# A change to a kernel

A Trainium2 kernel in raw Bass. Each change is traced through the code before it is run; then its result is given, and at the end why.

## The inputs

The reference program's inputs, by name, type and shape:

~~~text
x: float32 [8, 512, 256]
ctx_1024: float32 [8, 1024, 256]
mask_BxSxS2_bk1: bool [8, 512, 1024]
L0_xattn_Wq: float32 [256, 256]
L0_xattn_bq: float32 [256]
L0_xattn_Wk: float32 [256, 256]
L0_xattn_bk: float32 [256]
L0_xattn_Wv: float32 [256, 256]
L0_xattn_bv: float32 [256]
L0_xattn_Wo: float32 [256, 256]
L0_xattn_bo: float32 [256]
L0_ffn_Ws1: float32 [256, 1024]
L0_ffn_bs1: float32 [1024]
L0_ffn_Ws2: float32 [512, 256]
L0_ffn_bs2: float32 [256]
L0_ffn_We1: float32 [12, 256, 1536]
L0_ffn_be1: float32 [12, 1536]
L0_ffn_We2: float32 [12, 768, 256]
L0_ffn_be2: float32 [12, 256]
L0_ffn_Wr: float32 [256, 12]
L0_ffn_br: float32 [12]
~~~

## The kernel

This version passes the check below. Parts that the changes do not touch are left out, as marked.

~~~python
import concourse.bass as bass
from concourse import mybir
from contextlib import ExitStack
FP32, FP16, BF16 = mybir.dt.float32, mybir.dt.float16, mybir.dt.bfloat16
I32, U32, U8 = mybir.dt.int32, mybir.dt.uint32, mybir.dt.uint8
ALU, ACT, AX = mybir.AluOpType, mybir.ActivationFunctionType, mybir.AxisListType
P = 128
B, TQ, TK, D = 8, 512, 1024, 256
H, DH = 16, 16
LEFT = 2
QT = TQ // P
DT = D // P
N = B * TQ
NT = N // P
KC = 256
# ... lines 16 to 18 left out
E, HS, HR = 12, 512, 768
TAU = 1.5
DX = D + 5
# ... lines 22 to 25 left out
class Path:
# ... lines 27 to 29 left out
    def __init__(self, nc, ctx, name, chunks, buffers, masked, before=None):
# ... lines 31 to 33 left out
        self.per = dict(
            x_loaded=16, ctx_loaded=16 * c, res_loaded=16, mask_loaded=16, mask_ready=1,
# ... lines 36 to 44 left out
        if before is None:
            self.passed = ctx.enter_context(nc.semaphore(f"{name}_passed"))
            self.sem = {n: ctx.enter_context(nc.semaphore(f"{name}_{n}")) for n in self.per}
# ... lines 48 to 53 left out
    def start_ahead(self, eng):
        for n, s in self.sem.items():
            if self.ahead[n]:
                eng.sem_inc(s, self.ahead[n])
    def until(self, eng, name, count, alone=False):
        if isinstance(count, int) and count <= 0:
            return
        eng.wait_ge(self.sem[name], count + self.ahead[name])
        if alone and not isinstance(count, int):
            eng.sem_inc(self.passed, 1)
    def of(self, name, b, k):
        return b * self.per[name] + k
MISC = dict(oX3=1, cT=0, xT0=1, xT1=0, onT0=1, onT1=0, oX0=1, K=0, Q0=1, Q1=0, O0=1, O1=0,
            mT=1, oX1=0, oX2=1, V=0, x2T0=1, x2T1=0, R=1, rank=1, odd=0)
def attention(nc, path, io, keep, scratch):
    ctx = ExitStack()
    C, NB, general = path.nc_, path.buffers, path.masked
    sem, until, of, sem_per = path.sem, path.until, path.of, path.per
    def sb(name, shape, dt):
        return ctx.enter_context(nc.sbuf_tensor(f"{path.name}_{name}", shape, dt))
# ... lines 74 to 93 left out
    V = [sb(f"V{u}", [P, 2, H, 32], FP32) for u in range(nk)]
# ... lines 95 to 102 left out
        on = qf[:].rearrange("p o (u d) -> p (o u) d", d=D)
    else:
        on = sb("on", [P, QT, D], FP32)[:]
# ... lines 106 to 139 left out
    psM = [ctx.enter_context(nc.psum_tensor(f"{path.name}_psM{i}", [P, 512], FP32)) for i in range(2)]
# ... lines 141 to 171 left out
    def _(sp):
        def until_sp(name, count):
            until(sp, name, count, alone=True)
        def load_x(b):
            until_sp("xn_ready", of("xn_ready", b, 0))
            sp.dma_start(xbuf[:], x_v[b]).then_inc(sem["x_loaded"], 16)
# ... lines 178 to 205 left out
        def stack_k(b, u, i):
            until_sp("kstk_w", of("kstk_w", b, 32 * (i + 1)))
            until_sp("st_mm", of("st_mm", b - NB + 1, 0))
            for j in range(2):
# ... lines 210 to 213 left out
                if not general:
                    r = 64 * j + 49
                    row = scratch["kmask"][bass.ds(b, 1), path.chunks[i] * KC:(path.chunks[i] + 1) * KC]
                    sp.dma_start(Kz[kv(u, i)][r:r + MASK_ROWS, :, j, :],
                                 row.unsqueeze(1).to_broadcast([MASK_ROWS, NPAIR, KC])).then_inc(sem["kz_loaded"], 16)
# ... lines 219 to 237 left out
        def save_xn2(b):
            until_sp("xn2_ready", of("xn2_ready", b, 1))
            sp.dma_start(keep["xn2"][:, bass.ds(b * QT, QT), 0:D], xn2[:, :, 0:D]).then_inc(sem["xn2_saved"], 16)
# ... lines 241 to 553 left out
    def _(act):
        def high(what, dst, b, after, done, n=DT):
            for dt in range(n):
                until(act, after, of(after, b, dt + 1))
                nc.scalar.activation(dst[:, dt, :], psM[MISC[f"{what}{dt}"]][:], ACT.Copy).then_inc(sem[done], 1)
# ... lines 559 to 561 left out
        def cT_high(b, i):
            until(act, "v_mm", of("v_mm", b, i))
            until(act, "cT_mm", of("cT_mm", b, i + 1))
            nc.scalar.activation(cTh[:].rearrange("p a k -> p (a k)"), psM[MISC["cT"]][:], ACT.Copy).then_inc(sem["cTh"], 1)
        def q_high(b):
            until(act, "qstk_w", of("qstk_w", b, 0))
            for o in range(DT):
                until(act, "qf", of("qf", b, o + 1))
                nc.scalar.activation(qh[:, o, :], qf[:, o, :], ACT.Copy).then_inc(sem["qh"], 1)
        def k_high(b, i):
            until(act, "kstk_w", of("kstk_w", b, 32 * i))
            until(act, "kf", of("kf", b, i + 1))
            nc.scalar.activation(kh[:].rearrange("p a k -> p (a k)"), kf[:].rearrange("p a k -> p (a k)"),
                                 ACT.Copy).then_inc(sem["kh"], 1)
        def max_T(b):
            until(act, "m_rows", of("m_rows", b, 0))
            until(act, "mT_mm", of("mT_mm", b, 1))
            nc.scalar.activation(mT16[:], psM[MISC["mT"]][0:H, :], ACT.Copy).then_inc(sem["mT_ready"], 1)
        def exps(b, k, these=range(4)):
# ... lines 581 to 586 left out
        def out_T(b, g):
            until(act, "oX_mm", of("oX_mm", b, g - 1))
            until(act, "pv_mm", of("pv_mm", b, 2 * C * (g + 1)))
            nc.scalar.activation(oT[:, g % 2, :], psV[g % 2][:], ACT.Copy).then_inc(sem["oT_ready"], 1)
# ... lines 591 to 651 left out
    def _(dve):
# ... lines 653 to 663 left out
        def moments(b, src, st, mom, link):
            for t in range(QT):
                ins = nc.vector.bn_stats(st[:, t, :], src[:, t, :])
            ins.then_inc(sem[link], 1)
            until(dve, link, of(link, b, 1), alone=True)
            for t in range(QT):
                ins = nc.vector.bn_aggr(mom[:, t, :], st[:, t, :])
            ins.then_inc(sem[link], 1)
        def normalise(src, mom, rs, dst):
            for t in range(QT):
                ins = nc.vector.tensor_scalar(dst[:, t, 0:D], src[:, t, :], mom[:, t, 0:1], rs[:, t:t + 1],
# ... lines 675 to 690 left out
        def q_bias(b):
            for o in range(DT):
                until(dve, "ql", of("ql", b - 1, o + 1))
                until(dve, "q_mm", of("q_mm", b, o + 1))
                nc.vector.tensor_scalar(qf[:, o, :], psM[MISC[f"Q{o}"]][:], keep["bqk"][:, o:o + 1], DH ** -0.5,
                                        ALU.add, ALU.mult).then_inc(sem["qf"], 1)
        def k_bias(b, i):
            until(dve, "kl", of("kl", b, i))
            until(dve, "k_mm", of("k_mm", b, i + 1))
            for o in range(DT):
                ins = nc.vector.tensor_scalar(kf[:, o, :], psM[MISC["K"]][:, o * KC:(o + 1) * KC],
                                              keep["bqk"][:, 2 + o:3 + o], None, ALU.add)
            ins.then_inc(sem["kf"], 1)
        def v_bias(b, u, i):
            until(dve, "pv_mm", of("pv_mm", b - NB + 1, 0))
            until(dve, "v_mm", of("v_mm", b, i + 1))
            for t in range(2):
                ins = nc.vector.tensor_tensor(V[kv(u, i)][:, t, :, 0:DH],
                                              psM[MISC["V"]][:, t * D:(t + 1) * D].rearrange("p (h r) -> p h r", h=H),
                                              keep["bv"][:].rearrange("p (h r) -> p h r", h=H), ALU.add)
            ins.then_inc(sem["v_ready"], 1)
# ... lines 712 to 742 left out
        def residual(b):
            until(dve, "res_ready", of("res_ready", b, 1))
            for k in range(2):
                until(dve, "o_mm", of("o_mm", b, k + 1))
                dst = xres[:, 2 * k:2 * k + 2, :].rearrange("p t d -> p (t d)")
                nc.vector.tensor_tensor(dst, psM[MISC[f"O{k}"]][:], dst, ALU.add).then_inc(sem["x1_done"], 1)
# ... lines 749 to 761 left out
        def route(b):
            until(dve, "r_mm", of("r_mm", b, 1))
            until(dve, "rt_link", of("rt_link", b, 0))
            nc.vector.tensor_tensor(lg[:], psM[MISC["R"]][:, 0:QT * E].rearrange("p (t e) -> p t e", t=QT),
                                    keep["br"][:].unsqueeze(1).to_broadcast([P, QT, E]), ALU.add).then_inc(sem["rt_link"], 1)
            until(dve, "rt_link", of("rt_link", b, 1), alone=True)
            for t in range(QT):
                ins = nc.vector.max(top[:, t, :], lg[:, t, :])
            ins.then_inc(sem["rt_link"], 1)
            until(dve, "rt_link", of("rt_link", b, 2), alone=True)
            for t in range(QT):
                ins = nc.vector.max_index(topi[:, t, :], top[:, t, :], lg[:, t, :])
            ins.then_inc(sem["rt_link"], 1)
            until(dve, "rt_link", of("rt_link", b, 3))
            nc.vector.tensor_copy(keep["topf"][:, bass.ds(b * QT, QT), :], topi[:, :, 0:2]).then_inc(sem["rt_link"], 1)
            nc.vector.tensor_tensor(keep["gap"][:, bass.ds(b * QT, QT)], top[:, :, 1], top[:, :, 0], ALU.subtract)
            until(dve, "rt_link", of("rt_link", b, 4))
            for k in range(2):
                ins = nc.vector.tensor_tensor(keep["pick"][:, k, bass.ds(b * QT, QT), :],
                                              keep["iota_e"][:].unsqueeze(1).to_broadcast([P, QT, E]),
                                              keep["topf"][:, bass.ds(b * QT, QT), k:k + 1].to_broadcast([P, QT, E]), ALU.is_equal)
            ins.then_inc(sem["rt_link"], 1)
            until(dve, "rt_link", of("rt_link", b, 5))
            until(dve, "rank_mm", of("rank_mm", b, 0))
            nc.vector.tensor_tensor(picks[:], keep["pick"][:, 0, bass.ds(b * QT, QT), :],
                                    keep["pick"][:, 1, bass.ds(b * QT, QT), :], ALU.add).then_inc(sem["picks_ready"], 1)
        def places(b):
# ... lines 789 to 796 left out
            for k in range(2):
                ins = nc.vector.tensor_tensor(picked[:, k, :, :], place[:], keep["pick"][:, k, bass.ds(b * QT, QT), :], ALU.mult)
            ins.then_inc(sem["place_link"], 1)
            until(dve, "place_link", of("place_link", b, 3))
            nc.vector.tensor_reduce(posf[:].rearrange("p k t -> p (k t)"), picked[:].rearrange("p k t e -> p (k t) e"),
                                    AX.X, ALU.add).then_inc(sem["place_link"], 1)
            until(dve, "place_link", of("place_link", b, 4))
            nc.vector.tensor_copy(keep["row"][:, :, bass.ds(b * QT, QT)], posf[:])
# ... lines 805 to 924 left out
    def _(pool):
        def rstd_of(b, mom, link, rs, done, half):
            until(pool, link, of(link, b, 2))
            until(pool, done, of(done, b, 0), alone=True)
            nc.gpsimd.tensor_scalar(rs[:], mom[:, :, 1], EPS, None, ALU.add).then_inc(sem[half], 1)
# ... lines 930 to 941 left out
        def res_bias(b):
            until(pool, "res_loaded", of("res_loaded", b, 16))
            for t in range(QT):
                ins = nc.gpsimd.tensor_tensor(xres[:, t, :], xres[:, t, :], keep["bo"][:], ALU.add)
            ins.then_inc(sem["res_ready"], 1)
        def keep_x1(b):
            until(pool, "x1_done", of("x1_done", b, 2))
            for t in range(QT):
                ins = nc.gpsimd.tensor_tensor(keep["acc"][:, bass.ds(b * QT + t, 1), :].rearrange("p o d -> p (o d)"),
                                              xres[:, t, :], keep["bs2"][:], ALU.add)
            ins.then_inc(sem["acc_done"], 1)
# ... lines 953 to 960 left out
        def meta(b):
# ... lines 962 to 965 left out
            nc.gpsimd.tensor_scalar(mix[0][:], ratios[:], 1.0, None, ALU.add).then_inc(sem["meta_link"], 1)
# ... lines 967 to 969 left out
            nc.gpsimd.tensor_tensor(mix[2][:], ratios[:], mix[1][:], ALU.mult).then_inc(sem["meta"], 1)
            until(pool, "meta", of("meta", b, 1), alone=True)
            nc.gpsimd.tensor_copy(xn2[:, :, D + 1], mix[2][:])
            nc.gpsimd.tensor_tensor(xn2[:, :, D + 2], mix[1][:], mix[2][:], ALU.subtract).then_inc(sem["meta"], 1)
# ... lines 974 to 977 left out
        def sum_words(b):
            until(pool, "words_loaded", of("words_loaded", b, 32))
            nc.gpsimd.tensor_tensor(sums[:], words[:, 0, :], words[:, 1, :], ALU.add).then_inc(sem["summed"], 1)
            for t in range(2, QT):
                until(pool, "summed", of("summed", b, t - 1))
                nc.gpsimd.tensor_tensor(sums[:], sums[:], words[:, t, :], ALU.add).then_inc(sem["summed"], 1)
# ... lines 984 to 992 left out
        for tile in V:
            nc.gpsimd.memset(tile[:, :, :, DH + 1:32], 0.0)
            ins = nc.gpsimd.memset(tile[:, :, :, DH:DH + 1], 1.0)
        ins.then_inc(sem["cleared"], 1)
# ... lines 997 to 1038 left out
def setup(nc, ctx, io, keep, scratch, path_list):
    inner = ExitStack()
    def sb(name, shape, dt):
        return inner.enter_context(nc.sbuf_tensor(f"setup_{name}", shape, dt))
    def sem(name):
        return ctx.enter_context(nc.semaphore(f"setup_{name}"))
# ... lines 1045 to 1050 left out
    rows = sb("rows", [DH, 1024], FP16)
# ... lines 1052 to 1058 left out
    def _(sp):
        for i, w in enumerate(names):
            sp.dma_start(raw[i][:], io[w].rearrange("(o p) d -> p o d", p=P)).then_inc(loaded, 16)
        sp.dma_start(raw_r[:], io["Wr"].rearrange("(t p) e -> p t e", p=P)).then_inc(small, 16)
        sp.dma_start(mask_row[:], io["mask"][:, 0, :]).then_inc(small, 16)
        for i, v in enumerate(("bq", "bk")):
            sp.dma_start(raw_b[2 * i:2 * i + 2, :], io[v].rearrange("(o p) -> o p", p=P)).then_inc(small, 16)
        for v in ("bv", "bo", "bs2", "br"):
            sp.dma_start(keep[v][:], io[v].partition_broadcast(P)).then_inc(small, 16)
# ... lines 1068 to 1070 left out
        sp.dma_start(scratch["q_rows"], rows[:, 0:512]).then_inc(stored, 16)
        sp.dma_start(scratch["k_rows"], rows[:, 512:512 + KC]).then_inc(stored, 16)
# ... lines 1073 to 1077 left out
    def _(pool):
        nc.gpsimd.memset(rows[:, 0:512], 1.0)
        nc.gpsimd.memset(rows[:, 512:1024], 0.0).then_inc(link, 1)
        pool.wait_ge(link, 1)
        nc.gpsimd.memset(rows[0:1, 0:512], 0.0)
        nc.gpsimd.memset(rows[0:1, 512:512 + KC], 1.0).then_inc(consts, 1)
# ... lines 1084 to 1096 left out
        nc.gpsimd.tensor_copy(keep["iota_e"][:], keep["iota_i"][:])
# ... lines 1098 to 1118 left out
    def _(act):
        for i, w in enumerate(names):
            act.wait_ge(w_mm, i + 1)
            nc.scalar.activation(keep[f"{w}h"][:].rearrange("p a d -> p (a d)"), psA[i % 2][:], ACT.Copy).then_inc(w_high, 1)
# ... lines 1123 to 1125 left out
        nc.scalar.activation(keep["Wrh"][:], raw_r[:], ACT.Copy).then_inc(w_high, 1)
# ... lines 1127 to 1137 left out
def keep_tensors(nc, ctx):
    def sb(name, shape, dt):
        return ctx.enter_context(nc.sbuf_tensor(name, shape, dt))
    keep = {}
# ... lines 1142 to 1146 left out
        keep[v] = sb(v, [P, n], FP32)
# ... lines 1148 to 1154 left out
    keep["row"] = sb("row", [P, 2, NT], FP32)
    keep["iota_i"] = sb("iota_i", [P, E], I32)
    keep["iota_e"] = sb("iota_e", [P, E], FP32)
# ... lines 1158 to 1165 left out
    keep["pick"] = sb("pick", [P, 2, NT, E], FP16)
    return keep
def scratch_tensors(nc):
    def dram(name, shape, dt):
        return nc.dram_tensor(name, shape, dt).ap()
    return dict(qstk=dram("qstk", [2, D, TQ], FP16), kstk=dram("kstk", [2, D, KC], FP16),
                xs=dram("expert_in", [X_ROWS, DX], FP32),
                max_rows=dram("max_rows", [H, TQ], FP16), kmask=dram("kmask_rows", [B, TK], FP16), q_rows=dram("q_rows", [DH, TQ], FP16),
                k_rows=dram("k_rows", [DH, KC], FP16), zero_row=dram("zero_row", [1, NPAIR, TQ], FP16))
NB = 256
NBT = NB // P
NBLK = (2 * N + E * (NB - 1)) // NB
REGION = N + NB
X_ROWS = E * REGION + NB
FEW = 4
SH_PAIRS, EX_PAIRS = HS // P, HR // P
W1COLS, WCOLS = DT * 2 * HR, DT * 2 * HR + EX_PAIRS * D
PIECES = 2 * EX_PAIRS
PIECE = WCOLS // PIECES
class Stage:
    def __init__(self, nc, ctx, name, pairs):
# ... lines 1187 to 1193 stand in the diff
    start_ahead, until, of = Path.start_ahead, Path.until, Path.of
def feed_forward(nc, io, keep, scratch, shared, expert):
    ctx = ExitStack()
    def sb(name, shape, dt):
        return ctx.enter_context(nc.sbuf_tensor(f"ff_{name}", shape, dt))
    def semaphore(name):
        return ctx.enter_context(nc.semaphore(f"ff_{name}"))
    counts = sb("counts", [P, E], FP32)
    counts_i = sb("counts_i", [P, E], I32)
    blocks_i = sb("blocks_i", [P, E], I32)
    blocks = sb("blocks", [P, E], FP32)
    ones_e = sb("ones_e", [P, E], FP32)
    cum = sb("cum", [P, E], FP32)
    first = sb("first", [P, E], FP32)
    first_i = sb("first_i", [P, E + 1], I32)
    ends_i = sb("ends_i", [P, E], I32)
    beyond = sb("beyond", [P, E], FP32)
    number_i = sb("number_i", [P, NBLK + 1], I32)
    number = sb("number", [P, NBLK + 1], FP32)
    past = sb("past", [P, NBLK + 1, E], FP32)
    start = sb("start", [P, NBLK + 1], FP32)
    start_i = sb("start_i", [P, NBLK + 1], I32)
    last_pos = sb("last_pos", [P, 2, LEFT * QT], I32)
    chosen = sb("chosen", [P, 2, E], FP16)
    unchosen = sb("unchosen", [P, 2, E], FP32)
    before_it = sb("before_it", [P, 2, E], FP32)
# ... lines 1220 to 1226 stand in the diff
    zeros = sb("zeros", [P, NBT, DX], FP32)
    b_raw = sb("b_raw", [P, 3, P], FP32)
    b1T = sb("b1T", [P, 2 * EX_PAIRS * E], FP32)
    bs1T = sb("bs1T", [P, 2 * SH_PAIRS], FP32)
    st = [sb(f"st{u}", [P, WCOLS], FP32) for u in range(2)]
    raw_s1 = st[1][:, 0:DT * 2 * HS].rearrange("p (t f) -> p t f", t=DT)
    raw_s2 = st[1][:, DT * 2 * HS:DT * 2 * HS + SH_PAIRS * D].rearrange("p (t d) -> p t d", t=SH_PAIRS)
# ... lines 1234 to 1244 stand in the diff
    actf = sb("actf", [P, 2, NB], FP32)
    acth = sb("acth", [P, EX_PAIRS, NB], FP16)
    actl = sb("actl", [P, EX_PAIRS, NB], FP16)
    ysb = sb("ysb", [P, NBT, D], FP32)
    ysc = sb("ysc", [P, NBT, D], FP32)
    rowmeta = sb("rowmeta", [P, NBT, DX - D], FP32)
    eq = sb("eq", [P, NBT], FP32)
    taken = sb("taken", [P, 1 + NBT], FP32)
    filled = sb("filled", [P, NBT], FP32)
    wrow = sb("wrow", [P, NBT], FP32)
    trow = sb("trow", [P, NBT], I32)
    e_now = sb("e_now", [P, 1], FP32)
    def bank(name):
        return ctx.enter_context(nc.psum_tensor(f"ff_{name}", [P, 512], FP32))
    psH = [bank(f"psH{i}") for i in range(4)]
    psY = [bank(f"psY{i}") for i in range(2)]
    psX = bank("psX")
    psB = bank("psB")
    b_loaded, b_mm, b_ready = semaphore("b_loaded"), semaphore("b_mm"), semaphore("b_ready")
    link, cleared, zeroed = semaphore("link"), semaphore("cleared"), semaphore("zeroed")
    scattered, last_ready = semaphore("scattered"), semaphore("last_ready")
    table_ready, ratio_ready = semaphore("table_ready"), semaphore("ratio_ready")
    meta_link, free_mm, free_link, spare_ready = (semaphore(n) for n in ("meta_link", "free_mm", "free_link", "spare_ready"))
# ... lines 1268 to 1274 stand in the diff
    out_rows = io["out"].rearrange("b t d -> (b t) d")
    out_v = io["out"].rearrange("b (t p) d -> p (b t) d", p=P)
    def of(stage, name, m, k=0):
        return stage.of(name, m, k)
    def table(eng, which, e, most):
        return eng.value_load(which[0:1, bass.ds(e, 1)], min_val=0, max_val=most)
    def experts(eng, before, body, piece=None):
        eng.wait_ge(table_ready, 1)
        def one(half, u, n, at, last):
            e = half * 2 + u
            if before:
# ... lines 1286 to 1292 stand in the diff
                lead = PIECES // EX_PAIRS
                with eng.Fori(0, lead) as t:
                    def beside(j):
                        piece(e + 1, half + (1 + u), 1 - u, at, t * EX_PAIRS + j, j == 0)
                    own(t, beside)
                    with eng.If(t >= n):
                        for j in range(EX_PAIRS):
                            beside(j)
# ... lines 1301 to 1308 stand in the diff
            for u in range(2):
                one(half, u, sizes[u], firsts[u], last)
        with eng.Fori(0, E // 2 - 1) as half:
            both(half, False)
        both(E // 2 - 1, True)
    def shared_blocks(eng, body, lo, hi):
        if lo < hi - 1:
            with eng.Fori(lo, hi - 1) as m:
                body(m, True)
        body(hi - 1, False)
    shared_parts = [(s1[0][:, dt, :], s1[1][:, dt, :], raw_s1[:, dt, :]) for dt in range(DT)]
    shared_parts += [(s2[0][:], s2[1][:], raw_s2)]
    block = ctx.enter_context(nc.Block())
    @block.sync
    def _(sp):
        sp.dma_start(raw_s1, io["Ws1"].rearrange("(t p) f -> p t f", p=P)).then_inc(s_loaded, 16)
        sp.dma_start(raw_s2, io["Ws2"].rearrange("(t p) d -> p t d", p=P)).then_inc(s_loaded, 16)
        def until(stage, name, count):
            stage.until(sp, name, count, alone=True)
        def load_shared(m):
            until(shared, "xT_mm", of(shared, "xT_mm", m))
            sp.dma_start(xrow[shared][:], keep["xn2"][:, bass.ds(m * NBT, NBT), 0:D]).then_inc(shared.sem["x_loaded"], 16)
        load_shared(0)
        sp.dma_start(b_raw[0:72, 0, :], io["be1"].rearrange("e (t p) -> (e t) p", p=P)[0:72, :]).then_inc(b_loaded, 16)
# ... lines 1333 to 1338 stand in the diff
            until(shared, "y_ready", of(shared, "y_ready", m, 1))
            rows = bass.ds(m * NBT, NBT)
            sp.dma_start(out_v[:, rows, :], keep["acc"][:, rows, :]).then_inc(stored, 16)
        def zeros_after(e):
            rows = bass.ds(table(sp, ends_i, e, X_ROWS - NB), NB)
            sp.dma_start(xs[rows, :].rearrange("(j p) d -> p j d", p=P), zeros[:]).then_inc(zeroed, 16)
        with sp.Fori(0, 2) as m:
            load_shared(m + 2)
            store_out(m)
        with sp.Fori(0, E) as m:
            load_shared(m + 4)
            store_out(m + 2)
            zeros_after(m)
        sp.dma_start(xs[E * REGION:, :].rearrange("(j p) d -> p j d", p=P), zeros[:]).then_inc(zeroed, 16)
        sp.wait_ge(scattered, 2 * LEFT * QT * 16)
# ... lines 1354 to 1367 stand in the diff
        def wait_alone(sem, count):
            pool.wait_ge(sem, count)
            if not isinstance(count, int):
                pool.sem_inc(alone, 1)
        nc.gpsimd.memset(ones_e[:], 1.0)
        nc.gpsimd.iota(iota_f[:], pattern=[[1, P]], base=0, channel_multiplier=0)
        nc.gpsimd.memset(zeros[:, :, 0:D + 4], 0.0)
        nc.gpsimd.memset(zeros[:, :, D + 4:DX], 1.0)
        nc.gpsimd.iota(number_i[:], pattern=[[1, NBLK + 1]], base=0, channel_multiplier=0).then_inc(cleared, 1)
        pool.wait_ge(last_ready, 1)
        pool.wait_ge(ratio_ready, 1)
        now = slice(NT - LEFT * QT, NT)
        last = keep["xn2"][:, now, :]
        nc.gpsimd.memset(last[:, :, D + 4:DX], 0.0)
        nc.gpsimd.tensor_copy(last[:, :, D], keep["topf"][:, now, 0])
        nc.gpsimd.tensor_copy(last[:, :, D + 3], keep["tok"][:, now])
        nc.gpsimd.tensor_scalar(mix[0][:], ratio[:], 1.0, None, ALU.add).then_inc(meta_link, 1)
# ... lines 1385 to 1388 left out
        pool.wait_ge(meta_link, 3)
        nc.gpsimd.tensor_copy(last[:, :, D + 1], mix[2][:])
        nc.gpsimd.tensor_tensor(last[:, :, D + 2], mix[1][:], mix[2][:], ALU.subtract).then_inc(meta_link, 1)
        pool.wait_ge(meta_link, 4)
        for t in range(LEFT * QT):
            for k in range(2):
                pool.indirect_dma_start(out=xs[:, :], in_=keep["xn2"][:, NT - LEFT * QT + t, :], in_offset=None,
                                        out_offset=bass.IndirectOffsetOnAxis(ap=last_pos[:, k, t:t + 1], axis=0),
                                        bounds_check=X_ROWS - 1).then_inc(scattered, 16)
        def load_weights(e, u):
            pool.dma_start(st[u][:, 0:W1COLS].rearrange("p (t f) -> p t f", t=DT),
# ... lines 1400 to 1430 stand in the diff
                expert.until(pool, "t_link", of(expert, "t_link", n, 2 * j + 1), alone=True)
                nc.gpsimd.tensor_tensor(taken[:, j + 1:j + 2], rowmeta[:, j, 3:4], filled[:, j:j + 1], ALU.add)\
                    .then_inc(expert.sem["t_link"], 1)
                expert.until(pool, "t_link", of(expert, "t_link", n, 2 * j + 2), alone=True)
            nc.gpsimd.tensor_copy(taken[:, 0:1], taken[:, NBT:NBT + 1])
# ... lines 1436 to 1442 stand in the diff
                                        in_=ysc[:, j, :], in_offset=None, bounds_check=N - 1,
                                        compute_op=ALU.add).then_inc(expert.sem["added"], 16)
                expert.until(pool, "added", of(expert, "added", n, 16 * (j + 1)), alone=True)
            pool.sem_inc(expert.sem["row_done"], 1)
        experts(pool, start_expert, add_rows)
    @block.tensor
    def _(pe):
        pe.wait_ge(b_loaded, 48)
        for i, n in enumerate((72, 72, 2 * SH_PAIRS)):
            mm = nc.tensor.transpose(psB[:, 72 * i:72 * i + n], b_raw[0:n, i, :], keep["ident"][0:n, 0:n])
        mm.then_inc(b_mm, 1)
        def row_transposes(stage, m):
            stage.until(pe, "x_loaded", of(stage, "x_loaded", m, 16))
            stage.until(pe, "xl", of(stage, "xl", m))
            for dt in range(DT):
                for j in range(NBT):
                    mm = nc.tensor.transpose(psX[:, dt * NB + j * P:dt * NB + (j + 1) * P],
                                             xrow[stage][:, j, dt * P:(dt + 1) * P], keep["ident"][:])
            mm.then_inc(stage.sem["xT_mm"], 1)
        def ffn(stage, m, wa, wb, more):
            n = stage.pairs
            stage.until(pe, "xl", of(stage, "xl", m, 1))
            for j in range(n):
                stage.until(pe, "act", of(stage, "act", m, j + 1 - stage.banks))
                for half in range(2):
                    lo = (half * n + j) * P
                    terms = [(wa[0], xh), (wa[0], xl), (wa[1], xh)]
                    for dt in range(DT):
                        for i, (a, x) in enumerate(terms):
                            mm = nc.tensor.matmul(psH[j % stage.banks][:, half * NB:(half + 1) * NB], a[:, dt, lo:lo + P],
                                                  x[:, dt, :], start=(dt == 0 and i == 0), stop=(dt == DT - 1 and i == 2))
                mm.then_inc(stage.sem["h_mm"], 1)
            if more:
                row_transposes(stage, m + 1)
            stage.until(pe, "y_ready", of(stage, "y_ready", m))
            for j in range(n):
                stage.until(pe, "actl", of(stage, "actl", m, j + 1))
                for i in range(NBT):
                    terms = [(acth, wb[0]), (acth, wb[1]), (actl, wb[0])]
                    for s, (a, x) in enumerate(terms):
                        mm = nc.tensor.matmul(psY[i][:, 0:D], a[:, j, i * P:(i + 1) * P], x[:, j, :],
                                              start=(j == 0 and s == 0), stop=(j == n - 1 and s == 2))
            mm.then_inc(stage.sem["y_mm"], 1)
        row_transposes(shared, 0)
        pe.wait_ge(s_low, 3)
        def shared_block(m, more):
            ffn(shared, m, s1, s2, more)
# ... lines 1490 to 1494 left out
            .then_inc(free_mm, 1)
        pe.wait_ge(free_link, 2)
        for e in range(E):
            for t in range(2):
                mm = nc.tensor.matmul(psB[:, 320 + e:321 + e], passed_by[:, t, e, :], keep["ones16"][:, 0:1],
                                      start=(t == 0), stop=(t == 1))
        mm.then_inc(free_mm, 1)
        row_transposes(shared, 4)
        shared_blocks(pe, shared_block, 4, N // NB)
        row_transposes(expert, 0)
        def weights_ready(e, u, last):
# ... lines 1506 to 1512 stand in the diff
        for hi, lo, src in shared_parts:
            nc.scalar.activation(hi, src, ACT.Copy).then_inc(s_high, 1)
        act.wait_ge(b_mm, 1)
        nc.scalar.activation(b1T[:], psB[:, 0:144], ACT.Copy).then_inc(b_ready, 1)
        nc.scalar.activation(bs1T[:], psB[:, 144:144 + 2 * SH_PAIRS], ACT.Copy).then_inc(b_ready, 1)
        now = slice(NT - LEFT * QT, NT)
        nc.scalar.activation(ratio[:], keep["gap"][:, now], ACT.Exp, scale=1.0 / TAU).then_inc(ratio_ready, 1)
        act.wait_ge(b_ready, 2)
        act.sem_inc(b_ready, 1)
# ... lines 1522 to 1528 stand in the diff
                if j == 0:
                    stage.until(act, "y_mm", of(stage, "y_mm", m))
                nc.scalar.activation(acth[:, j, :], actf[:, j % 2, :], ACT.Copy).then_inc(stage.sem["acth"], 1)
            for j in range(n):
# ... lines 1533 to 1539 stand in the diff
                    beside(j)
            high(n - 1)
            if more:
# ... lines 1543 to 1549 stand in the diff
                if not isinstance(use, int):
                    act.sem_inc(alone, 1)
                if done is not None:
                    expert.until(act, "y_mm", done, alone=True)
# ... lines 1554 to 1568 stand in the diff
            for j in range(NBT):
                ins = nc.scalar.activation(ysc[:, j, :], ysb[:, j, :], ACT.Copy, scale=wrow[:, j:j + 1])
            ins.then_inc(expert.sem["y_scaled"], 1)
        experts(act, biases_ready, expert_rows, high_piece)
    @block.vector
    def _(dve):
        steps = [0]
        def then(ins):
            steps[0] += 1
            ins.then_inc(link, 1)
            dve.wait_ge(link, steps[0])
        nc.vector.tensor_copy(last_pos[:], keep["row"][:, :, NT - LEFT * QT:NT]).then_inc(last_ready, 1)
        for i, (hi, lo, src) in enumerate(shared_parts):
# ... lines 1582 to 1585 left out
        then(nc.vector.tensor_scalar(counts_i[:], counts[:], float(NB - 1), None, ALU.add))
        then(nc.vector.tensor_scalar(blocks_i[:], counts_i[:], NB.bit_length() - 1, None, ALU.logical_shift_right))
# ... lines 1588 to 1604 left out
        nc.vector.tensor_scalar(unchosen[:], chosen[:], float(-N), float(N), ALU.mult, ALU.add).then_inc(free_link, 1)
        def spare_rows():
# ... lines 1607 to 1610 left out
            for t in range(2):
                ins = nc.vector.tensor_tensor(passed_by[:, t, :, :], iota_row[:].unsqueeze(1).to_broadcast([P, E, P]),
                                              before_it[:, t, :].unsqueeze(2).to_broadcast([P, E, P]), ALU.is_ge)
            ins.then_inc(free_link, 1)
            dve.wait_ge(free_mm, 2)
            nc.vector.tensor_scalar(spare[:], psB[:, 320:320 + E], tokf[:, 0:1], None, ALU.add).then_inc(spare_ready, 1)
# ... lines 1617 to 1620 left out
        def ffn(stage, m, bias, more, result, beside=None):
            n = stage.pairs
            def low(j):
                stage.until(dve, "acth", of(stage, "acth", m, j + 1))
                if j == 0:
                    stage.until(dve, "y_mm", of(stage, "y_mm", m))
                nc.vector.tensor_tensor(actl[:, j, :], actf[:, j % 2, :], acth[:, j, :], ALU.subtract)\
                    .then_inc(stage.sem["actl"], 1)
            for j in range(n):
                stage.until(dve, "actl", of(stage, "actl", m, j - 1))
                stage.until(dve, "gelu", of(stage, "gelu", m, j + 1))
                nc.vector.scalar_tensor_tensor(actf[:, j % 2, :], psH[j % stage.banks][:, 0:NB], bias[:, j:j + 1],
                                               gel[:, j % 2, :], ALU.add, ALU.mult).then_inc(stage.sem["act"], 1)
                if j:
                    low(j - 1)
                if beside:
                    beside(j)
            low(n - 1)
            if more:
                row_low(stage, m + 1)
            stage.until(dve, "y_mm", of(stage, "y_mm", m, 1))
            result(m).then_inc(stage.sem["y_ready"], 1)
        def add_shared(m):
            for i in range(NBT):
                rows = keep["acc"][:, bass.ds(m * NBT + i, 1), :].rearrange("p o d -> p (o d)")
                ins = nc.vector.tensor_tensor(rows, psY[i][:, 0:D], rows, ALU.add)
            return ins
        row_low(shared, 0)
        def low_piece(e, use, u, done, k, begins):
            dve.wait_ge(w_high, e * PIECES + k + 1)
            dve.sem_inc(alone, 1)
            cols = bass.ds(k * PIECE, PIECE)
            nc.vector.tensor_tensor(wx[u][1][:, cols], st[u][:, cols], wx[u][0][:, cols], ALU.subtract).then_inc(w_low, 1)
        with dve.Fori(0, PIECES // SH_PAIRS) as m:
            ffn(shared, m, bs1T, True, add_shared, lambda j: low_piece(0, 1, 0, None, m * SH_PAIRS + j, j == 0))
        shared_blocks(dve, lambda m, more: ffn(shared, m, bs1T, more, add_shared), PIECES // SH_PAIRS, 4)
        spare_rows()
# ... lines 1658 to 1690 stand in the diff
    ctx = ExitStack()
    with ctx:
        keep, scratch = keep_tensors(nc, ctx), scratch_tensors(nc)
        fast = Path(nc, ctx, "fast", [TK // KC - 1], 2, False)
        whole = Path(nc, ctx, "whole", list(range(TK // KC)), 1, True, before=fast)
        shared, expert = Stage(nc, ctx, "shared", SH_PAIRS), Stage(nc, ctx, "expert", EX_PAIRS)
        setup(nc, ctx, io, keep, scratch, [fast, shared, expert])
        attention(nc, fast, io, keep, scratch)
        odd = nc.values_load(keep["odd_i"][0:1, 0:1], min_val=0, max_val=P)
        with nc.If(odd > 0):
            attention(nc, whole, io, keep, scratch)
        feed_forward(nc, io, keep, scratch, shared, expert)
_INS = dict(x="x", ctx="ctx_1024", mask="mask_BxSxS2_bk1", Wq="L0_xattn_Wq", bq="L0_xattn_bq", Wk="L0_xattn_Wk",
            bk="L0_xattn_bk", Wv="L0_xattn_Wv", bv="L0_xattn_bv", Wo="L0_xattn_Wo", bo="L0_xattn_bo",
            Ws1="L0_ffn_Ws1", bs1="L0_ffn_bs1", Ws2="L0_ffn_Ws2", bs2="L0_ffn_bs2", We1="L0_ffn_We1",
            be1="L0_ffn_be1", We2="L0_ffn_We2", be2="L0_ffn_be2", Wr="L0_ffn_Wr", br="L0_ffn_br")
def kernel(**inputs):
# ... lines 1708 to 1712 left out
    arrays, io = {}, {}
    for short, name in _INS.items():
        a = _np.ascontiguousarray(inputs[name])
        arrays[f"in_{name}_dram"] = a
        io[short] = nc.dram_tensor(f"in_{name}_dram", a.shape, _mybir.dt.from_np(a.dtype), kind="ExternalInput").ap()
    io["out"] = nc.dram_tensor("out_0_dram", (B, TQ, D), FP32, kind="ExternalOutput").ap()
# ... lines 1719 to 1721 left out
~~~

## The check

Each version is built for the chip and then run in the instruction-level simulator with its race detector on. The run must end, and the outputs must be finite and agree with the reference within bounds. A version can fail by a data race, a semaphore race, a deadlock, NaN or inf, wrong values, a read of memory that it has not written, or a refusal by the build. The simulator fills memory that was never written with NaN and refuses most reads of bytes that still belong to an earlier tile.

## Change 1, to the kernel above

~~~diff
--- before.py
+++ after.py
@@ -1187,7 +1187,7 @@
         self.pairs = pairs
         self.banks = 4 if pairs % 4 == 0 else 3
         self.per = dict(x_loaded=16, xT_mm=1, xh=1, xl=1, h_mm=pairs, gelu=pairs, act=pairs, acth=pairs,
-                        actl=pairs, y_mm=1, y_ready=1, meta=1, w_link=1, w_set=1, t_link=2 * NBT, t_set=1, y_scaled=1, added=16 * NBT, row_done=1)
+                        actl=pairs, y_mm=1, y_ready=1, meta_loaded=16, w_link=1, w_set=1, t_link=2 * NBT, t_set=1, y_scaled=1, added=16 * NBT, row_done=1)
         self.ahead = dict(self.per, added=0)
         self.passed = ctx.enter_context(nc.semaphore(f"{name}_passed"))
         self.sem = {n: ctx.enter_context(nc.semaphore(f"{name}_{n}")) for n in self.per}
@@ -1220,7 +1220,6 @@
     iota_f = sb("iota_f", [P, P], I32)
     iota_row = sb("iota_row", [P, P], FP32)
     tokf = sb("tokf", [P, 2], FP32)
-    passed_by = sb("passed_by", [P, 2, E, P], FP16)
     spare = sb("spare", [P, E], FP32)
     ratio = sb("ratio", [P, LEFT * QT], FP32)
     mix = [sb(f"mix{k}", [P, LEFT * QT], FP32) for k in range(3)]
@@ -1234,11 +1233,13 @@
     s1 = [sb(f"s1{x}", [P, DT, 2 * HS], FP16) for x in "hl"]
     s2 = [sb(f"s2{x}", [P, SH_PAIRS, D], FP16) for x in "hl"]
     wx = [[sb(f"wx{x}{u}", [P, WCOLS], FP16) for x in "hl"] for u in range(2)]
+    passed_by = wx[1][0][:, 0:2 * E * P].rearrange("p (t e i) -> p t e i", t=2, e=E)
     w1 = [[part[:, 0:W1COLS].rearrange("p (t f) -> p t f", t=DT) for part in wx[u]] for u in range(2)]
     w2 = [[part[:, W1COLS:].rearrange("p (t d) -> p t d", t=EX_PAIRS) for part in wx[u]] for u in range(2)]
-    b1 = [sb(f"b1{u}", [P, 2 * EX_PAIRS], FP32) for u in range(2)]
-    b2 = [sb(f"b2{u}", [P, D], FP32) for u in range(2)]
-    xrow = {stage: sb(f"xrow{i}", [P, NBT, n], FP32) for i, (stage, n) in enumerate(((shared, D), (expert, DX)))}
+    b1a = sb("b1a", [P, EX_PAIRS], FP32)
+    b1g = sb("b1g", [P, EX_PAIRS], FP32)
+    b2 = sb("b2", [P, E, D], FP32)
+    xrow = {stage: sb(f"xrow{i}", [P, NBT, D], FP32) for i, stage in enumerate((shared, expert))}
     xh = sb("xh", [P, DT, NB], FP16)
     xl = sb("xl", [P, DT, NB], FP16)
     gel = sb("gel", [P, 2, NB], FP32)
@@ -1268,7 +1269,7 @@
     s_loaded, s_high, s_low = semaphore("s_loaded"), semaphore("s_high"), semaphore("s_low")
     w_loaded = [semaphore(f"w_loaded{u}") for u in range(2)]
     w_high, w_low = semaphore("w_high"), semaphore("w_low")
-    b2_loaded, b_set, e_set = semaphore("b2_loaded"), semaphore("b_set"), semaphore("e_set")
+    b2_loaded, e_set, g_set, a_set = (semaphore(n) for n in ("b2_loaded", "e_set", "g_set", "a_set"))
     alone = semaphore("alone")
     stored = semaphore("stored")
     xs = scratch["xs"]
@@ -1286,7 +1287,7 @@
                 before(e, u, last)
             def own(t, beside=None):
                 with eng.If(t < n):
-                    body(u, nc.s_assert_within(at + t, 0, NBLK - 1, skip_runtime_bounds_check_because=
+                    body(e, u, nc.s_assert_within(at + t, 0, NBLK - 1, skip_runtime_bounds_check_because=
                                                "t < n, and an expert's last block is within all experts' blocks"), beside)
             lead = 0
             if piece and (not last or u == 0):
@@ -1301,8 +1302,10 @@
             with eng.Fori(lead, FEW) as t:
                 own(t)
             with eng.If(n > FEW):
-                with eng.Fori(FEW, N // NB) as t:
-                    own(t)
+                with eng.Fori(1, N // NB // FEW) as group:
+                    with eng.If(n > group * FEW):
+                        with eng.Fori(0, FEW) as t:
+                            own(group * FEW + t)
         def both(half, last):
             sizes = [table(eng, blocks_i, half * 2 + u, N // NB) for u in range(2)]
             firsts = [table(eng, first_i, half * 2 + u, NBLK - 1) for u in range(2)]
@@ -1333,6 +1336,8 @@
         sp.dma_start(b_raw[0:72, 1, :], io["be1"].rearrange("e (t p) -> (e t) p", p=P)[72:144, :]).then_inc(b_loaded, 16)
         sp.dma_start(b_raw[0:2 * SH_PAIRS, 2, :], io["bs1"].rearrange("(t p) -> t p", p=P)).then_inc(b_loaded, 16)
         load_shared(1)
+        sp.dma_start(b2[:].rearrange("p e d -> p (e d)"), io["be2"].rearrange("e d -> (e d)").partition_broadcast(P))\
+            .then_inc(b2_loaded, 16)
         sp.wait_ge(table_ready, 1)
         sp.wait_ge(cleared, 1)
         def store_out(m):
@@ -1354,14 +1359,16 @@
         sp.wait_ge(zeroed, (E + 1) * 16)
         def load_rows(n):
             until(expert, "xT_mm", of(expert, "xT_mm", n))
-            until(expert, "meta", of(expert, "meta", n))
-            row = table(sp, start_i, n, X_ROWS - NB)
-            sp.dma_start(xrow[expert][:], xs[bass.ds(row, NB), :].rearrange("(j p) d -> p j d", p=P))\
-                .then_inc(expert.sem["x_loaded"], 16)
+            rows = xs[bass.ds(table(sp, start_i, n, X_ROWS - NB), NB), :].rearrange("(j p) d -> p j d", p=P)
+            sp.dma_start(xrow[expert][:], rows[:, :, 0:D]).then_inc(expert.sem["x_loaded"], 16)
+            until(expert, "w_link", of(expert, "w_link", n))
+            until(expert, "w_set", of(expert, "w_set", n))
+            until(expert, "t_set", of(expert, "t_set", n))
+            sp.dma_start(rowmeta[:], rows[:, :, D:DX]).then_inc(expert.sem["meta_loaded"], 16)
         load_rows(0)
         for m in range(E + 2, N // NB):
             store_out(m)
-        experts(sp, None, lambda u, n, beside: load_rows(n + 1))
+        experts(sp, None, lambda e, u, n, beside: load_rows(n + 1))
         sp.wait_ge(stored, 16 * N // NB)
     @block.gpsimd
     def _(pool):
@@ -1400,31 +1407,19 @@
                            io["We1"][e].rearrange("(t p) f -> p t f", p=P)).then_inc(w_loaded[u], 16)
             pool.dma_start(st[u][:, W1COLS:].rearrange("p (t d) -> p t d", t=EX_PAIRS),
                            io["We2"][e].rearrange("(t p) d -> p t d", p=P)).then_inc(w_loaded[u], 16)
-        def load_biases(e, u):
-            pool.dma_start(b2[u][:], io["be2"][e].partition_broadcast(P)).then_inc(b2_loaded, 16)
-            wait_alone(b2_loaded, e * 16 + 16)
-            nc.gpsimd.tensor_copy(b1[u][:], b1T[:, bass.ds(e * 2 * EX_PAIRS, 2 * EX_PAIRS)]).then_inc(b_set, 1)
         load_weights(0, 0)
         pool.wait_ge(s_low, 3)
         load_weights(1, 1)
-        pool.wait_ge(b_ready, 3)
-        load_biases(0, 0)
-        def row_meta(n):
-            expert.until(pool, "x_loaded", of(expert, "x_loaded", n, 16), alone=True)
-            nc.gpsimd.tensor_copy(rowmeta[:], xrow[expert][:, :, D:DX]).then_inc(expert.sem["meta"], 1)
-        row_meta(0)
         pool.wait_ge(spare_ready, 1)
         pool.wait_ge(stored, 16 * N // NB)
         def start_expert(e, u, last):
             nc.gpsimd.tensor_copy(taken[:, 0:1], spare[:, bass.ds(e, 1)]).then_inc(e_set, 1)
             wait_alone(e_set, e + 1)
-            if not last or u == 0:
-                load_biases(e + 1, 1 - u)
             if not last:
                 wait_alone(w_low, (e + 1) * PIECES)
                 load_weights(e + 2, u)
-        def add_rows(u, n, beside):
-            expert.until(pool, "meta", of(expert, "meta", n, 1), alone=True)
+        def add_rows(e, u, n, beside):
+            expert.until(pool, "meta_loaded", of(expert, "meta_loaded", n, 16), alone=True)
             for j in range(NBT):
                 nc.gpsimd.tensor_tensor(filled[:, j:j + 1], rowmeta[:, j, 4:5], taken[:, j:j + 1], ALU.mult)\
                     .then_inc(expert.sem["t_link"], 1)
@@ -1436,7 +1431,6 @@
             nc.gpsimd.tensor_copy(trow[:], taken[:, 1:1 + NBT]).then_inc(expert.sem["t_set"], 1)
             expert.until(pool, "t_set", of(expert, "t_set", n, 1), alone=True)
             expert.until(pool, "w_set", of(expert, "w_set", n, 1), alone=True)
-            row_meta(n + 1)
             expert.until(pool, "y_scaled", of(expert, "y_scaled", n, 1), alone=True)
             for j in range(NBT):
                 pool.indirect_dma_start(out=out_rows, out_offset=bass.IndirectOffsetOnAxis(ap=trow[:, j:j + 1], axis=0),
@@ -1506,7 +1500,7 @@
             pe.wait_ge(w_low, (e + 1) * PIECES)
             if not isinstance(e, int):
                 pe.sem_inc(alone, 1)
-        experts(pe, weights_ready, lambda u, n, beside: ffn(expert, n, w1[u], w2[u], True))
+        experts(pe, weights_ready, lambda e, u, n, beside: ffn(expert, n, w1[u], w2[u], True))
     @block.scalar
     def _(act):
         act.wait_ge(s_loaded, 32)
@@ -1522,7 +1516,7 @@
         def row_high(stage, m):
             stage.until(act, "xT_mm", of(stage, "xT_mm", m, 1))
             nc.scalar.activation(xh[:].rearrange("p t n -> p (t n)"), psX[:], ACT.Copy).then_inc(stage.sem["xh"], 1)
-        def ffn(stage, m, bias, more, beside=None):
+        def ffn(stage, m, gate_bias, more, beside=None):
             n = stage.pairs
             def high(j):
                 stage.until(act, "act", of(stage, "act", m, j + 1))
@@ -1533,7 +1527,7 @@
                 stage.until(act, "act", of(stage, "act", m, j - 1))
                 stage.until(act, "h_mm", of(stage, "h_mm", m, j + 1))
                 nc.scalar.activation(gel[:, j % 2, :], psH[j % stage.banks][:, NB:2 * NB], ACT.Gelu,
-                                     bias=bias[:, n + j:n + j + 1]).then_inc(stage.sem["gelu"], 1)
+                                     bias=gate_bias[:, j:j + 1]).then_inc(stage.sem["gelu"], 1)
                 if j:
                     high(j - 1)
                 if beside:
@@ -1543,7 +1537,7 @@
                 row_high(stage, m + 1)
         row_high(shared, 0)
         def shared_block(m, more):
-            ffn(shared, m, bs1T, more)
+            ffn(shared, m, bs1T[:, SH_PAIRS:], more)
         def high_piece(e, use, u, done, k, begins):
             if begins:
                 act.wait_ge(w_loaded[u], use * 32)
@@ -1554,15 +1548,16 @@
             cols = bass.ds(k * PIECE, PIECE)
             nc.scalar.activation(wx[u][0][:, cols], st[u][:, cols], ACT.Copy).then_inc(w_high, 1)
         with act.Fori(0, PIECES // SH_PAIRS) as m:
-            ffn(shared, m, bs1T, True, lambda j: high_piece(0, 1, 0, None, m * SH_PAIRS + j, j == 0))
+            ffn(shared, m, bs1T[:, SH_PAIRS:], True, lambda j: high_piece(0, 1, 0, None, m * SH_PAIRS + j, j == 0))
         shared_blocks(act, shared_block, PIECES // SH_PAIRS, N // NB)
         row_high(expert, 0)
         def biases_ready(e, u, last):
-            act.wait_ge(b_set, e + 1)
+            nc.scalar.activation(b1g[:], b1T[:, bass.ds((e * 2 + 1) * EX_PAIRS, EX_PAIRS)], ACT.Copy).then_inc(g_set, 1)
+            act.wait_ge(g_set, e + 1)
             if not isinstance(e, int):
                 act.sem_inc(alone, 1)
-        def expert_rows(u, n, beside):
-            ffn(expert, n, b1[u], True, beside)
+        def expert_rows(e, u, n, beside):
+            ffn(expert, n, b1g, True, beside)
             expert.until(act, "y_ready", of(expert, "y_ready", n, 1))
             expert.until(act, "w_set", of(expert, "w_set", n, 1))
             expert.until(act, "row_done", of(expert, "row_done", n))
@@ -1658,33 +1653,35 @@
         row_low(shared, 4)
         shared_blocks(dve, lambda m, more: ffn(shared, m, bs1T, more, add_shared), 4, N // NB)
         row_low(expert, 0)
+        dve.wait_ge(b2_loaded, 16)
         def row_weights(n, j):
             if j == 3:
-                expert.until(dve, "meta", of(expert, "meta", n, 1), alone=True)
+                expert.until(dve, "meta_loaded", of(expert, "meta_loaded", n, 16), alone=True)
                 nc.vector.scalar_tensor_tensor(eq[:], rowmeta[:, :, 0], e_now[:], rowmeta[:, :, 2], ALU.is_equal, ALU.mult)\
                     .then_inc(expert.sem["w_link"], 1)
             if j == 4:
                 expert.until(dve, "w_link", of(expert, "w_link", n, 1), alone=True)
                 expert.until(dve, "y_scaled", of(expert, "y_scaled", n), alone=True)
                 nc.vector.tensor_tensor(wrow[:], eq[:], rowmeta[:, :, 1], ALU.add).then_inc(expert.sem["w_set"], 1)
-        def expert_block(u, n, beside):
+        def expert_block(e, u, n, beside):
             def with_weights(j):
                 row_weights(n, j)
                 if beside:
                     beside(j)
-            ffn(expert, n, b1[u], True, expert_rows(u), with_weights)
-        def expert_rows(u):
+            ffn(expert, n, b1a, True, expert_rows(e), with_weights)
+        def expert_rows(e):
             def rows(n):
                 expert.until(dve, "y_scaled", of(expert, "y_scaled", n))
                 for i in range(NBT):
-                    ins = nc.vector.tensor_tensor(ysb[:, i, :], psY[i][:, 0:D], b2[u][:], ALU.add)
+                    ins = nc.vector.tensor_tensor(ysb[:, i, :], psY[i][:, 0:D], b2[:, bass.ds(e, 1), :].rearrange("p o d -> p (o d)"), ALU.add)
                 return ins
             return rows
         def biases_ready(e, u, last):
-            dve.wait_ge(b_set, e + 1)
+            nc.vector.tensor_copy(e_now[:], keep["iota_e"][:, bass.ds(e, 1)])
+            nc.vector.tensor_copy(b1a[:], b1T[:, bass.ds(e * 2 * EX_PAIRS, EX_PAIRS)]).then_inc(a_set, 1)
+            dve.wait_ge(a_set, e + 1)
             if not isinstance(e, int):
                 dve.sem_inc(alone, 1)
-            nc.vector.tensor_copy(e_now[:], keep["iota_e"][:, bass.ds(e, 1)])
         experts(dve, biases_ready, expert_block, low_piece)
     ctx.close()
 def xattn_moe(nc, io):
~~~

### Trace

1. Hunks in order.
- `Stage.per`: `meta=1` becomes `meta_loaded=16`.
- The buffer `passed_by` is dropped, then defined as a view of `wx[1][0]`.
- `b1[u]` becomes `b1a` and `b1g`; `b2[u]` becomes one `[P, E, D]` tile; the expert `xrow` shrinks to D columns.
- Semaphore `b_set` becomes `g_set` and `a_set`.
- `experts` passes `e` to `body`; the loop from FEW to 16 is split into groups.
- SP loads `b2` once. `load_rows` becomes two DMAs, into `xrow` and `rowmeta`.
- Pool loses `load_biases`, `row_meta` and the `b_ready` wait.
- PE lambda: signature only.
- ACT: `gate_bias`, and a copy into `b1g`.
- DVE: a `b2_loaded` wait, `meta_loaded` waits, `b1a`, and `b2` indexed by `e`.

2. Does `passed_by` fit? It takes columns 0 to 2·12·128 = 3072 of WCOLS = 3072+1536 = 4608, FP16 in both. It fits, and the view order (t, e, i) matches the indexing.

3. Who else uses `wx[1][0]` near that time? The early pieces are `low_piece(0, 1, 0, ...)` and `high_piece(0, 1, 0, ...)`, so u=0 and `wx[0]`. The first write to `wx[1][0]` is ACT's piece for expert 1, during expert 0. If expert 0 has n=0, the pieces run with no FFN in front: `with eng.If(t >= n)`. Can ACT then overtake PE's reads? ACT first does `row_high(expert, 0)`, which waits on `xT_mm` of the expert stage. PE raises that in `row_transposes(expert, 0)`, issued after the matmuls on `passed_by`. The Trainium skill's TensorE page states that matmuls start and complete in program order, so the reads are over. DVE's write of the view precedes them through `free_link`. Closed in both cases.

4. Semaphore arithmetic for `rowmeta`. `ahead` is `per`, so `meta_loaded` starts at 16. Block 0 waits 16+16 = 32, block 1 waits 48, and block 42 waits 16·42+32 = 704. Each is met only by the full sixteen of its DMA.

5. When may SP overwrite `rowmeta`? `load_rows(n)` waits on `w_link`, `w_set` and `t_set` at n+1, meaning n blocks done. For n=0 the integer count 0 returns at once. The readers are: `eq` on columns 0 and 2, with inc `w_link`; `wrow` on column 1, with inc `w_set`; Pool `filled` on column 4 and `taken` on column 3, each followed by a `t_link` wait before the `trow` copy that raises `t_set`. All five columns are covered.

6. Can two `meta_loaded` DMAs overlap, so that a wait is met by mixed increments? Load n+1 needs `w_link` and `t_set` of block n. DVE and Pool raise those only after their own waits on `meta_loaded` of n. There is no overlap, and no later increment races either wait.

7. Does SP now block in a cycle? At block n it issues the x load for n+1, then waits for DVE's j=4 and Pool's `t_set` of block n. DVE needs `meta_loaded` of n, already issued, and `y_scaled` of n-1. PE's `row_transposes(n+1)`, inside its FFN of n, needs only the x DMA that was issued before SP's new waits. Pool reaches block n after `y_scaled` of n-1, which needs x of n, and SP issued that during block n-1. In block 42 the same holds, with load 43 indexed in `start_i` of NBLK+1 = 44 entries. For `start_expert`, the `w_low` counts come from DVE's pieces, which follow ACT's. No cycle.

8. `xrow` reuse: the old code also waited on `meta`, because Pool read `xrow`. Pool no longer reads it. PE's transposes are the only reader and `xT_mm` covers them. Source `rows[:, :, 0:D]` and destination `[P, 2, 256]` agree, and so do `rows[:, :, D:DX]` and `[P, 2, 5]`. The DRAM writes were waited for through `scattered` and `zeroed`.

9. The last load into `rowmeta`, after the last block, has no waiter. Does anything touch the tile afterwards? `experts` is followed only by `sp.wait_ge(stored, ...)` and the end of the block. No later printed access or wait meets that DMA. What leaving the block does with a pending increment is not printed, so this stays a residual doubt.

10. Biases. `b1T` has 12 columns per expert. `b1a` takes `e*12` to `e*12+5`; `b1g` takes `(e*2+1)*6 = e*12+6` onward. For e=11 that is 138 to 143 of 144. `bs1T[:, SH_PAIRS:]` with j gives the old n+j for the shared stage.

11. Who orders `b1T` for its new readers? ACT waits `b_ready` 2, so its own read is after the write. DVE has waited on `gelu` of the shared blocks, raised by ACT after that wait. The removed Pool wait is not needed for either.

12. Same-engine hazards on the new copies. ACT waits `g_set` e+1 before a gelu uses `b1g`. DVE waits `a_set` e+1, and the `e_now` copy stands ahead of the counted one. For overwriting: before the end of a block ACT's `high(5)` has waited `act` 6, which follows `gelu` 6. DVE's `low(5)` waits `acth` 6, which follows `act` 6. The earlier reads are finished. The `e_now` read is finished through `w_link`.

13. `b2`: one 12288-byte row per partition, broadcast from contiguous `be2`. DVE waits `b2_loaded` 16 before the experts and nobody writes it again. The operand is `[P, 256]` SBUF beside PSUM `psY`, legal on VectorE.

14. Loop split: 16//4 = 4, so groups 1, 2, 3 with t 0 to 3 give 4 to 15, as before. With n=6, group 1 runs trips 4 and 5, and groups 2 and 3 are skipped on every engine alike. With n=8, `n > 8` skips group 2. `at + t` keeps its range.

15. Space. Added: 12288+48 = 12336 bytes. Removed: 6144+96+2048+40 = 8328. Growth is 4008 bytes. Large tiles: `st` 36864, `wx` 36864, `s1` and `s2` 12288, `zeros` 2088, `xn2` about 33408, `acc` about 32768, projection weights about 8192, `xh`/`xl`/`gel`/`actf` 6144, `acth`/`actl` 6144, `ysb`/`ysc` 4096, `xrow` 4096, `b2` 12288, `iota_f`/`iota_row`/`b_raw`/`b1T` 3136, `bv`/`bo`/`bs2` 3072. That is 201448 so far. Visible small tiles (`past` 2112, `pick` 1536 and the rest) bring it near 207500. The Trainium skill's SBUF page gives about 208 KiB, 212992 bytes. Some `keep` tiles are left out, so the total cannot be closed, but the printed part leaves about 5 KB.

16. Weighing. No printed line yields a certain fault. The riskiest new access is ACT's first write to `wx[1][0]` over `passed_by`, closed by the `xT_mm` wait in `row_high(expert, 0)`. The DMA refill of `rowmeta` is closed by `w_link`, `w_set` and `t_set`. Doubts remain over the unwaited last meta load and the tight space. The forecast is that it passes.

Verdict before the run: it passes the check (chance of passing: 75 in 100).

### Result

The version failed with a semaphore race.

~~~text
SemaphoreRace: The program ends on core 0 but no engine of the core is ordered after these semaphore increments. Wait for each on core 0 before the program ends (a plain Pool drain also waits for Pool's own DMAs):
  semaphore $209 expert_meta_loaded: SP (I-13144) (incremented it to 656)
~~~

## Trying a fix

Step 9's doubt is the fault: `expert_meta_loaded` starts at 16, so 656 marks the fortieth load, `load_rows(39)`, after last block 38. Something must wait on every `rowmeta` load; SP inside `load_rows` needs no runtime block total. The last `xrow` load is already waited on by `row_transposes`.

~~~diff
--- before.py
+++ after.py
@@ -1366,4 +1366,5 @@
             until(expert, "t_set", of(expert, "t_set", n))
             sp.dma_start(rowmeta[:], rows[:, :, D:DX]).then_inc(expert.sem["meta_loaded"], 16)
+            until(expert, "meta_loaded", of(expert, "meta_loaded", n, 16))
         load_rows(0)
         for m in range(E + 2, N // NB):
~~~

SP waits for 16n+32, exactly the count after load n, so load 39 is waited on at 656. The x load is issued earlier and the new wait depends only on a DMA already issued, so no cycle arises. Later increments follow this wait in SP's order. No memory is added. The remaining risk is a fault in the output values, which the message gives no sign of having compared, or in instructions the extra wait adds. Chance of passing: 91 in 100.

The patched version passed the check.

The run confirms that waiting on SP for each `rowmeta` load clears the message and that the outputs agree; the patched version was not run on a chip. The wait cures the fault but adds more order than needed: earlier loads already had waits on DVE and Pool. It gives up an overlap, since SP's `store_out` calls after `load_rows(0)` now start only once that `rowmeta` load has landed.

## Why change 1 failed

The rule comes from the message: some engine must be ordered after every DMA's semaphore increment before the program ends. Before the change `x_loaded` was the only increment of a load, and both PE's `row_transposes(stage, m + 1)` and Pool's `row_meta(n + 1)` waited for it. No later use of `rowmeta` is printed, so the outputs need not change; harm on a chip is unclear and not run.

The trace in hindsight. Step 9 stood at the fault and let it go. It found that the last load into `rowmeta` had no waiter, but asked only whether anything touches the tile afterwards and left the pending increment as "a residual doubt". Step 16 then wrote "No printed line yields a certain fault" and forecast a pass in spite of that doubt, though the printed lines already show the missing wait.

The printed code showed the opposite custom: SP ends with `sp.wait_ge(stored, 16 * N // NB)`, and Pool waits for its last `added`. Counting SP's `load_rows(n + 1)` against the waits at n in `add_rows` and `row_weights` gives one increment of 16 more than is ever waited for.

Step 6 concluded that "no later increment races either wait". That is right for waits inside the blocks, but it does not cover the end of the program.

Step 4's 704 is the wait of the largest possible block, 42. In this run the last wait of the failing version is for 640. Step 15's space doubt did not come about, since the program was built, and the patched version passed without a second fault.

To carry over. When a change splits a prefetch that runs one block ahead into two DMAs with separate semaphores, follow each semaphore to its last increment and find an engine that is ordered after that increment before the program ends, by a wait or, for Pool's own DMAs, by a plain Pool drain. The same holds for any other DMA's semaphore increment in the program. Doing this only for the half that kept its old reader is not enough.
